# A change to a kernel

A Trainium2 kernel in raw Bass. Each change is traced through the code before it is run; then its result is given, and at the end why.

## The inputs

From the reference program:

~~~python
kernel_name = 'mk_early_fusion_embed_d1_tok_img768_r4_0c78fc'
~~~

The reference program's inputs, by name, type and shape:

~~~text
x: float32 [32, 64, 64, 3]
x_txt: int32 [32, 77]
itok_BS_0_99: int32 [32, 77]
itok_BS_1_36498: int32 [32, 77]
itok_BS_0_2047: int32 [32, 77]
fside_BS_concept_values: float32 [32, 77]
mask_BS_f1_0: float32 [32, 77]
mask_BS_i2_0: int32 [32, 77]
L0_tok_W: float32 [768, 192]
L0_tok_b: float32 [192]
L0_tok_pos_emb: float32 [16, 192]
L0_txt_concept_emb: float32 [12500, 192]
L0_txt_segment_emb: float32 [3, 192]
L0_txt_w_age: float32 [1, 16]
L0_txt_phi_age: float32 [1, 16]
L0_txt_merge_w: float32 [193, 192]
L0_txt_merge_b: float32 [192]
L0_txt_proj_w: float32 [240, 192]
L0_txt_proj_b: float32 [192]
L0_attn_W_Q: float32 [12, 192, 64]
L0_attn_b_Q: float32 [12, 64]
L0_attn_W_K: float32 [12, 192, 64]
L0_attn_b_K: float32 [12, 64]
L0_attn_W_V: float32 [12, 192, 64]
L0_attn_b_V: float32 [12, 64]
L0_attn_W_O: float32 [12, 64, 192]
L0_attn_b_O: float32 [192]
L0_ffn_ln1_g: float32 [192]
L0_ffn_ln1_b: float32 [192]
L0_ffn_qkv_w: float32 [192, 576]
L0_ffn_proj_w: float32 [192, 192]
L0_ffn_proj_b: float32 [192]
L0_ffn_ln2_g: float32 [192]
L0_ffn_ln2_b: float32 [192]
L0_ffn_gate_w: float32 [192, 8]
L0_ffn_gate_b: float32 [8]
L0_ffn_w1: float32 [8, 192, 768]
L0_ffn_b1: float32 [8, 768]
L0_ffn_w2: float32 [8, 768, 192]
L0_ffn_b2: float32 [8, 192]
~~~

## The kernel

This version passes the check below. Parts that the changes do not touch are left out, as marked.

~~~python
import math
from contextlib import ExitStack
import numpy as np
import concourse.bass as bass
from concourse import mybir
ALU = mybir.AluOpType
ACT = mybir.ActivationFunctionType
# ... lines 8 to 13 stand in the diff
HALF = D // 2
VOCAB, N_SEG, T_EMB, MAX_POS = 12500, 3, 16, 512
HEADS, DH1, DH2 = 12, 64, 16
E, FF = 8, 768
EPS = 1e-5
NEG = -1e30
TT = 112
NT = B * S_TXT // TT
assert NT * TT == B * S_TXT
PEEL = 8
PATCH, IMG = 16, 64
KP = PATCH * PATCH * 3
# ... lines 26 to 28 left out
G = 4
NG = B // G
SL = 96
GT = G * SL
UH = 4
UN = HEADS // UH
PAIRS = HEADS * DH1 // 128
SIXES = 2
TOPK = 2
ROW = D + 2
REGION = -(-(B * S + 128) // 128) * 128
# ... lines 40 to 46 stand in the diff
LP, CJ = 124, 6
NP_ = B * S // (LP * CJ)
# ... lines 49 to 54 left out
def at_least(eng, sem, value):
    if not isinstance(value, int) or value > 0:
        eng.wait_ge(sem, value)
# ... lines 58 to 60 left out
        self.has_a, self.has_b, self.has_c, self.has_n = parts_of(n)
        self.fills, self.units = fills_of(n), units_of(n)
# ... lines 63 to 71 left out
def parts_of(n):
    return n < NG, 1 <= n <= NG, n >= 2, n < NG - 1
def count_before(n, i, of, per):
    first = sum(len(of(m)) for m in range(n)) // per
# ... lines 76 to 80 left out
    a, b, _, _ = parts_of(n)
    return [(kind, g, u) for g in range(G) for u in range(UN) for kind, on in (("a", a), ("b", b)) if on]
def posts_of(n, step):
    units, found = units_of(n), []
    for lag in (LAG_PROJ + 1, LAG_PROJ):
        k = step - lag
        if 0 <= k < len(units) and units[k][2] == UN - 1:
            kind, g, _ = units[k]
            if lag == LAG_PROJ:
# ... lines 90 to 98 stand in the diff
    f += [("v", g, h) for g in range(G) for h in range(2)] if a else []
    f += [("gate",)] if c else []
    f += [(w, k) for k in range(SIXES) for w in ("q2", "k2")] + [("v2", 0), ("v2", 1)] if b else []
# ... lines 102 to 108 stand in the diff
    txt_d = dram("txt_d", [B * S_TXT, D])
    img_d = dram("img_d", [B * N_PATCH, D])
    ord_d = dram("ord_d", [B, S_TXT])
    r_d = dram("r_d", [B * S, D])
    xs_d = dram("xs_d", [XS_ROWS, ROW])
    y_d = dram("y_d", [Y_ROWS, D])
    ctx = ExitStack()
    with ctx:
        scope = [ctx]
        def sb(name, shape, dt=F32):
            return scope[0].enter_context(nc.sbuf_tensor(name, shape, dt))
        def sem(name):
# ... lines 121 to 130 stand in the diff
        b2col = sb("b2col", [HALF, 2])
        base_row = sb("base_row", [128, E])
# ... lines 133 to 140 stand in the diff
        g1col, b1col = sb("g1col", [HALF, 2]), sb("b1col", [HALF, 2])
# ... lines 142 to 144 left out
        earlier = sb("earlier", [SL, SL])
        head_rows = sb("head_rows", [HALF, HEADS // SIXES])
        neg_half = sb("neg_half", [SL, G])
# ... lines 148 to 156 stand in the diff
        runsum = sb("runsum", [SL, E])
        lns = [{"stats": sb(f"ln{k}_stats", [SL, G, 6]), "mv": sb(f"ln{k}_mv", [SL, G, 2]),
# ... lines 159 to 172 stand in the diff
        ids = sb("ids", [TT, NT], I32)
        keep = sb("keep", [TT, NT, 2])
# ... lines 175 to 197 left out
        scope[0] = attn_scope
        h_res = sb("h_res", [SL, G, D])
        n1 = sb("n1", [SL, G, D])
        y0 = sb("y0", [SL, G, D])
# ... lines 202 to 209 stand in the diff
        q2T = sb("q2T", [HALF, SIXES, GT])
# ... lines 211 to 216 left out
        z1T = sb("z1T", [128, PAIRS, SL])
        z2T = sb("z2T", [HALF, 2, SL])
# ... lines 219 to 227 stand in the diff
        scope[0] = moe_scope
        xt = sb("xt", [128, 4, ROW])
        xT = sb("xT", [HALF + 1, 2, 2, 128])
        w1_now = sb("w1_now", [HALF + 1, 2, 2, FF])
        hidT = sb("hidT", [128, 2, FF])
        y_raw = sb("y_raw", [128, 2, D])
# ... lines 234 to 240 stand in the diff
            order_chain order_stored order_loaded img_w_loaded img_sel_ready tok_staged tokT_done tok_ready ids_ready masks_ready arg_chain arg_ready sines_ready
# ... lines 242 to 252 stand in the diff
            last_chain last_out out_stored apart""".split()}
        for e in range(E):
            s[f"expert_loaded{e}"] = sem(f"expert_loaded{e}")
# ... lines 256 to 258 left out
        g_bank, s_bank, t_bank, z_bank = banks[0:2], banks[2:4], banks[4:6], banks[6:8]
# ... lines 260 to 265 left out
        def text_loads():
# ... lines 267 to 274 left out
            return pairs
        def attn_loads():
# ... lines 277 to 288 stand in the diff
                      (b1col[:], t["L0_ffn_ln1_b"].rearrange("(c p) -> p c", p=HALF)),
                      (bo_row[:], t["L0_attn_b_O"].unsqueeze(0).broadcast_to([SL, D])),
                      (pb_row[:], t["L0_ffn_proj_b"].unsqueeze(0).broadcast_to([SL, D])),
                      (gb_row[:], t["L0_ffn_gate_b"].unsqueeze(0).broadcast_to([SL, E])),
# ... lines 293 to 306 stand in the diff
            with eng.Fori(PEEL // 2, NT // 2) as i:
                for p in range(2):
                    step(i, p)
            for k in range(NT, NT + 6):
                if k == NT + 1 and before_drain:
# ... lines 312 to 324 left out
        def expert_steps(eng, step):
# ... lines 326 to 330 left out
            for k in range(NTILE // 4 * 4, NTILE + 2):
                step(k // 4, k % 4)
        def xtile_at(i, p, lag):
# ... lines 334 to 339 stand in the diff
            tile, place = at
# ... lines 341 to 347 stand in the diff
        def half_count(i, p, lag):
            return i * 2 + (p - lag) // 2
        def evacuated(eng, b, *label):
            bank, _, before = b.fill(*label)
            eng.wait_ge(s[f"fill_free{bank}"], before + 1)
        def filled(eng, b, *label):
            bank, before, _ = b.fill(*label)
            eng.wait_ge(s["fill_done"], before + 1)
            return g_bank[bank], s[f"fill_free{bank}"]
        def wait_apart(eng, sem, value):
            at_least(eng, sem, value)
            if not isinstance(value, int):
                eng.sem_inc(s["apart"], 1)
        block = ctx.enter_context(nc.Block())
        @block.sync
        def _(sp):
# ... lines 364 to 376 left out
            sp.dma_start(qrow[:].rearrange("p a b -> p (a b)"), t["quarter"].broadcast_to([TT, 3 * T_EMB])).then_inc(s["sine_rows_loaded"], 16)
            sp.wait_ge(s["order_stored"], 16)
            sp.dma_start(tok_f[:, 3, :], flat_tokens(ord_d)).then_inc(s["order_loaded"], 16)
            for to, of in attn_loads():
                sp.dma_start(to, of, allow_slow_non_contiguous=True).then_inc(s["attn_w_loaded"], 16)
# ... lines 382 to 387 stand in the diff
                sp.dma_start(h_in[0:N_PATCH, :, :], img_d.rearrange("(b s) d -> s b d", s=N_PATCH)[:, bass.ds(g * G, G), :]).then_inc(s["h_loaded"], 16)
                sp.dma_start(h_in[N_PATCH:S, :, :], txt_d.rearrange("(b s) d -> s b d", s=S_TXT)[:, bass.ds(g * G, G), :]).then_inc(s["h_loaded"], 16)
# ... lines 390 to 394 left out
            def load_first_group():
                sp.wait_ge(s["img_stored"], 64)
                for par in range(2):
                    sp.wait_ge(s[f"text_stored{par}"], 16 * (NT // 2 - 3))
                sp.wait_ge(s["attn_pool_consts"], 1)
                load_h(0)
# ... lines 401 to 432 stand in the diff
                    load_tile(*at)
# ... lines 434 to 450 left out
        def _(pool):
            links = [0]
            def link(ins):
                links[0] += 1
                ins.then_inc(s["pool_chain"], 1)
                pool.wait_ge(s["pool_chain"], links[0])
            link(pool.memset(ident[:], 0.0))
            pool.affine_select(out=ident[:], in_=ident[:], compare_op=ALU.not_equal, fill=1.0, base=0,
                               pattern=[[-1, 128]], channel_multiplier=1).then_inc(s["ident_ready"], 1)
# ... lines 460 to 464 left out
# ... lines 465 to 473 stand in the diff
            link(pool.iota(part_id[:], pattern=[[0, 1]], base=0, channel_multiplier=1, allow_small_or_imprecise_dtypes=True))
            link(pool.iota(base_row[:], pattern=[[REGION, E]], base=0, channel_multiplier=0, allow_small_or_imprecise_dtypes=True))
            pool.wait_ge(s["ids_ready"], 1)
            for tile in range(NT):
# ... lines 478 to 483 stand in the diff
            link(pool.affine_select(out=head_rows[:], in_=head_rows[:], compare_op=ALU.is_ge, fill=0.0, base=0,
                                    pattern=[[-DH2, HEADS // SIXES]], channel_multiplier=1))
            link(pool.affine_select(out=head_rows[:], in_=head_rows[:], compare_op=ALU.is_ge, fill=0.0, base=DH2 - 1,
                                    pattern=[[DH2, HEADS // SIXES]], channel_multiplier=-1))
# ... lines 488 to 494 left out
            link(pool.affine_select(out=earlier[:], in_=earlier[:], compare_op=ALU.is_gt, fill=0.0, base=0,
                                    pattern=[[1, SL]], channel_multiplier=-1))
            link(pool.affine_select(out=earlier[:], in_=earlier[:], compare_op=ALU.is_ge, fill=0.0, base=S - 1,
                                    pattern=[[0, SL]], channel_multiplier=-1))
            link(pool.memset(neg_half[:], -0.5))
            link(pool.iota(from_end[:], pattern=[[-1, E]], base=E, channel_multiplier=0, allow_small_or_imprecise_dtypes=True))
# ... lines 501 to 507 stand in the diff
                pool.wait_ge(s[f"ln{k}_var"], g + 1)
                pool.tensor_tensor(lns[k]["rstd"][:], lns[k]["var"][:], neg_half[:], ALU.pow).then_inc(s[f"ln{k}_rstd"], 1)
# ... lines 510 to 526 left out
            def scatter(b, k):
                if b.has_c and k < TOPK * G:
# ... lines 529 to 532 left out
                    pool.indirect_dma_start(out=xs_d, out_offset=bass.IndirectOffsetOnAxis(ap=posi[0:S, choice, g:g + 1], axis=0),
                                            in_=rows[0:S, choice, g, :], in_offset=None).then_inc(s["scattered"], 16)
            def residual_row(b, step):
                for label in posts_of(b.n, step):
# ... lines 537 to 545 stand in the diff
                for step in range(b.steps + 1):
# ... lines 547 to 549 left out
                if b.has_a:
                    power(1, b.i)
# ... lines 552 to 561 stand in the diff
                    wait_apart(pool, s["scattered"], (b.i - 1) * (16 * TOPK * G))
                    pool.tensor_copy(rows[:, 1, :, 0:D], rows[:, 0, :, 0:D]).then_inc(s["rows_copied"], 1)
# ... lines 564 to 573 stand in the diff
                    wait_apart(pool, s["y_ready"], tile + 1)
                    pool.indirect_dma_start(out=y_d, out_offset=bass.IndirectOffsetOnAxis(ap=xt[:, place, D:D + 1].bitcast(I32), axis=0),
                                            in_=y_row[:, place % 2, :], in_offset=None).then_inc(s[f"y_stored{place % 2}"], 16)
            expert_steps(pool, scatter_rows)
        @block.scalar
        def _(act):
# ... lines 580 to 596 left out
            def text(i, p):
                if (at := tile_at(i, p, 0)) is not None:
# ... lines 599 to 609 left out
                    act.copy(f2[:, par, D:F2W - 2], turns[:, bass.ds(tile, 1), :].rearrange("p a b -> p (a b)")).then_inc(s["sines_copied"], 1)
                if (at := tile_at(i, p, 4)) is not None:
                    tile, par = at
                    act.wait_ge(s["feat_done"], tile + 1)
# ... lines 614 to 626 stand in the diff
                act.wait_ge(s[f"text_stored{par}"], 16 * (NT // 2))
            def body(b):
                if b.has_a:
                    for k in range(PAIRS):
                        bank, free = filled(act, b, "q", k)
# ... lines 632 to 656 left out
                for step in range(b.steps):
# ... lines 658 to 666 left out
                    for label in posts_of(b.n, step):
                        if label[0] == "zT":
                            bank, free = filled(act, b, *label)
                            act.copy(z1T[:, 3 * label[2]:3 * label[2] + 3, :].rearrange("p a b -> p (a b)"), bank[:, 0:3 * SL]).then_inc(free, 1)
# ... lines 671 to 683 stand in the diff
                copy_w1(act, act.copy, 1, i, p)
# ... lines 685 to 692 left out
        def _(dve):
# ... lines 694 to 715 left out
            def link(ins):
                chain[0] += 1
                ins.then_inc(s["arg_chain"], 1)
                dve.wait_ge(s["arg_chain"], chain[0])
# ... lines 720 to 768 left out
            def stats_of(k, g, src):
# ... lines 770 to 776 left out
                dve.tensor_scalar(ln["var"][:], ln["mv"][:, :, 1], EPS, None, ALU.add).then_inc(s[f"ln{k}_var"], 1)
            def normalise(k, g, dst, src):
                ln = lns[k]
# ... lines 780 to 785 stand in the diff
                dve.wait_ge(s["attn_pool_consts"], 1)
# ... lines 787 to 792 stand in the diff
            def affine_copy(bank, free, pair, dst, scale, shift):
# ... lines 794 to 803 left out
                def link(ins):
                    n[0] += 1
                    ins.then_inc(s["route"], 1)
                    dve.wait_ge(s["route"], g * ROUTE + n[0])
# ... lines 808 to 824 left out
                link(dve.tensor_copy(rt["before"][:, 0], runsum[:]))
                for j in range(1, G):
                    link(dve.tensor_tensor(rt["before"][:, j], rt["before"][:, j - 1], rt["sel"][:, j - 1], ALU.add))
                link(dve.tensor_tensor(runsum[:], rt["before"][:, G - 1], rt["sel"][:, G - 1], ALU.add))
# ... lines 829 to 841 left out
                    link(dve.tensor_tensor(rt["at"][:], rt["pos"][:], rt[pick][:], ALU.mult))
                    link(dve.tensor_reduce(posf[:, k], rt["at"][:], AX.X, ALU.add))
                dve.tensor_copy(posi[:], posf[:]).then_inc(s["pos_ready"], 1)
                assert n[0] == ROUTE, n[0]
            def body(b):
# ... lines 847 to 859 left out
                for step in range(b.steps):
# ... lines 861 to 879 left out
                    for label in posts_of(b.n, step):
                        if label[0] == "wo":
# ... lines 882 to 885 left out
                            dve.tensor_tensor(h_res[:, g], bank[0:SL, 0:D], h_res[:, g], ALU.add).then_inc(free, 1)
                        if label[0] == "pj":
                            g = label[1]
                            bank, free = filled(dve, b, *label)
                            if g == 0:
# ... lines 891 to 896 stand in the diff
                if b.has_b:
# ... lines 898 to 912 left out
            def link(ins):
                links[0] += 1
                ins.then_inc(s["tables"], 1)
                dve.wait_ge(s["tables"], links[0])
# ... lines 917 to 923 stand in the diff
            link(dve.tensor_scalar(tb["nt"][:], tb["whole"][:], 1.0, None, ALU.max))
# ... lines 925 to 942 stand in the diff
# ... lines 943 to 950 left out
            def expert(i, p):
                if (at := xtile_at(i, p, -1)) is not None:
                    features(at[0], at[1] % 2)
# ... lines 954 to 960 stand in the diff
                    at_least(dve, s[f"y_stored{place % 2}"], half_count(i, p, 1) * 16)
                    dve.tensor_scalar(y_row[:, place % 2, :], y_raw[:, place % 2, :], xt[:, place, D + 1:D + 2], None, ALU.mult).then_inc(s["y_ready"], 1)
# ... lines 963 to 971 left out
        def _(pe):
# ... lines 973 to 1026 left out
            def turn_pair(bank, src, pair):
                for j in range(2):
# ... lines 1029 to 1034 stand in the diff
                for pair in range(2):
                    turn_pair(g_bank[pair], n0, pair).then_inc(s["fill_done"], 1)
            text_steps(pe, text, first_turns)
            pe.wait_ge(s["gelu_done"], NT)
# ... lines 1039 to 1044 stand in the diff
                for other in reads:
                    if b.fill(*other)[0] != bank:
                        evacuated(pe, b, *other)
                return g_bank[bank]
            def body(b):
                if b.has_a:
# ... lines 1051 to 1060 stand in the diff
                    for pair in range(2):
                        turn_pair(open_fill(b, "h2T", pair), rows[:, 0], pair).then_inc(s["fill_done"], 1)
                if b.has_b:
                    pe.wait_ge(s["ln2_norm"], b.i * G)
                    for pair in range(2):
                        turn_pair(open_fill(b, "yT", pair), y0, pair).then_inc(s["fill_done"], 1)
                if b.has_a:
# ... lines 1068 to 1076 stand in the diff
                    for g in range(G):
                        for c in range(2):
                            ins = pe.matmul(bank[0:SL, g * E:(g + 1) * E], h2T[:, c, g * SL:(g + 1) * SL], wgate[:, c, :], start=c == 0, stop=c == 1)
                    ins.then_inc(s["fill_done"], 1)
# ... lines 1081 to 1099 left out
                for step in range(b.steps):
# ... lines 1101 to 1136 left out
                    for label in posts_of(b.n, step):
# ... lines 1138 to 1144 left out
                        elif what == "z2T":
# ... lines 1146 to 1151 stand in the diff
                        else:
# ... lines 1153 to 1162 stand in the diff
            pe.wait_ge(s["moe_ones"], 2)
            def turn_rows(tile, place, loads):
                pe.wait_ge(s[f"xt_loaded{place}"], loads * 16)
# ... lines 1166 to 1170 left out
            def expert(i, p):
                tile = i * 4 + p
                if xtile_at(i, p, 0) is not None:
                    pe.wait_ge(s["xT_ready"], tile + 1)
                    for h in range(2):
                        pe.wait_ge(s[f"w1_copied{h}"], tile + 1)
                        at_least(pe, s[f"hid_ready{h}"], tile)
                        for j in range(3):
                            first = (3 * h + j) * 128
# ... lines 1180 to 1183 left out
                if (at := xtile_at(i, p, -1)) is not None:
# ... lines 1185 to 1197 stand in the diff
L0_tok_pos_emb L0_txt_concept_emb L0_txt_segment_emb L0_txt_w_age L0_txt_phi_age L0_txt_merge_w L0_txt_merge_b L0_txt_proj_w
# ... lines 1199 to 1222 left out
~~~

## The check

Each version is built for the chip and then run in the instruction-level simulator with its race detector on. The run must end, and the outputs must be finite and agree with the reference within bounds. A version can fail by a data race, a semaphore race, a deadlock, NaN or inf, wrong values, a read of memory that it has not written, or a refusal by the build. The simulator fills memory that was never written with NaN and refuses most reads of bytes that still belong to an earlier tile.

## Change 1, to the kernel above

~~~diff
--- before.py
+++ after.py
@@ -8,6 +8,7 @@
 AX = mybir.AxisListType
 F32 = mybir.dt.float32
 I32 = mybir.dt.int32
+F32R = mybir.dt.float32r
 B, S_TXT, N_PATCH = 32, 77, 16
 S = S_TXT + N_PATCH
 D = 192
@@ -40,7 +41,6 @@
 SLOTS = TOPK * B * S
 NTILE = -(-SLOTS // 128) + E - 1 + (-(-SLOTS // 128) + E - 1) % 2
 W_COLS = 2 * FF + FF // 128 * D + D
-SPACER = 4140
 SPARE = NTILE - SLOTS // 128 + 1
 XS_ROWS = E * REGION + SPARE * 128
 Y_ROWS = SLOTS + (E + SPARE) * 128
@@ -90,9 +90,11 @@
                 found += [("zT", g, 0), ("zT", g, 1)] if kind == "a" else [("z2T", g)]
             else:
                 found += [("wo", g)] if kind == "a" else [("pj", g)]
+    if parts_of(n)[3] and step == len(units) + 1:
+        found += [("nT", 0), ("nT", 1)]
     return found
 def fills_of(n):
-    a, b, c, nxt = parts_of(n)
+    a, b, c, _ = parts_of(n)
     f = [(w, k) for k in range(PAIRS) for w in ("q", "k")] if a else []
     f += [("h2T", 0), ("h2T", 1)] if c else []
     f += [("yT", 0), ("yT", 1)] if b else []
@@ -102,7 +104,7 @@
     f += [("rank",)] if c else []
     for step in range(len(units_of(n)) + LAG_PROJ + 2):
         f += posts_of(n, step)
-    return f + ([("nT", 0), ("nT", 1)] if nxt else [])
+    return f
 def program(nc, t, out):
     def dram(name, shape):
         return nc.dram_tensor(name, shape, F32, kind="Internal").ap()
@@ -121,10 +123,12 @@
             return ctx.enter_context(nc.semaphore(name))
         banks = [ctx.enter_context(nc.psum_tensor(f"bank{k}", [128, 512], F32)) for k in range(8)]
         ident = sb("ident", [128, 128])
-        zero_rows = sb("zero_rows", [128, E + SPARE, ROW])
-        tail_at = sb("tail_at", [128, E], I32)
+        zero_rows = sb("zero_rows", [128, max(E, SPARE), ROW])
+        tail_row = sb("tail_row", [1, E], I32)
+        rows = sb("rows", [SL, TOPK, G, ROW])
+        posi = sb("posi", [SL, TOPK, G], I32)
         counts = sb("counts", [128, E])
-        tile_place = sb("tile_place", [1, NTILE], I32)
+        tile_expert = sb("tile_expert", [1, NTILE], I32)
         tile_row = sb("tile_row", [1, NTILE], I32)
         ones_first = sb("ones_first", [SL, 128])
         g2col = sb("g2col", [HALF, 2])
@@ -133,8 +137,9 @@
         part_id = sb("part_id", [128, 1])
         weights_scope = ctx.enter_context(ExitStack())
         scope[0] = weights_scope
-        wq, wk_, wo = sb("wq", [HALF, 2, HEADS * DH1]), sb("wk", [HALF, 2, HEADS * DH1]), sb("wo", [128, PAIRS, D])
-        wv = sb("wv", [HALF + 1, 2, HEADS * DH1])
+        (wq_hi, wq_lo), (wk_hi, wk_lo), (wv_hi, wv_lo) = (
+            [sb(f"{n}_{part}", [HALF + more, 2, HEADS * DH1]) for part in ("hi", "lo")] for n, more in (("wq", 0), ("wk", 0), ("wv", 1)))
+        wo = sb("wo", [128, PAIRS, D])
         bq, bk = sb("bq", [128, PAIRS]), sb("bk", [128, PAIRS])
         wqkv2, wp2 = sb("wqkv2", [HALF, 2, 3 * D]), sb("wp2", [HALF, 2, D])
         wgate = sb("wgate", [HALF, 2, E])
@@ -148,9 +153,7 @@
         from_end = sb("from_end", [SL, E])
         dest0 = sb("dest0", [SL, G, TOPK])
         h_in = sb("h_in", [SL, G, D])
-        n0 = sb("n0", [SL, G, D])
         nT = sb("nT", [HALF + 1, 2, GT])
-        kbd = sb("kbd", [128, PAIRS, G, 2, SL])
         v1 = sb("v1", [SL, G, HEADS, DH1 + 1])
         k2bd = sb("k2bd", [HALF, HEADS, G, SL])
         v2 = sb("v2", [SL, G, HEADS, DH2 + 1])
@@ -159,14 +162,26 @@
                 "var": sb(f"ln{k}_var", [SL, G]), "rstd": sb(f"ln{k}_rstd", [SL, G])} for k in range(4)]
         tb = {n: sb(f"tb_{n}", [1, E]) for n in ("x", "up", "whole", "nt", "end", "jump", "one")}
         tt_ = {n: sb(f"tt_{n}", [1, NTILE]) for n in ("t", "e", "s")}
+        image_scope = ctx.enter_context(ExitStack())
+        scope[0] = image_scope
+        xpatch = sb("xpatch", [128, 4, KP])
+        w_img = sb("w_img", [128, KP // 128, D])
+        patchT = sb("patchT", [128, 2, KP // 128, 128])
+        img_h = sb("img_h", [128, 4, D])
+        image_scope.close()
+        whole_scope = ctx.enter_context(ExitStack())
+        scope[0] = whole_scope
+        wq, wk_, wv = sb("wq", [HALF, 2, HEADS * DH1]), sb("wk", [HALF, 2, HEADS * DH1]), sb("wv", [HALF + 1, 2, HEADS * DH1])
+        whole_scope.close()
+        scope[0] = weights_scope
+        kbd = sb("kbd", [128, PAIRS, G, 2, SL])
+        nT_lo = sb("nT_lo", [HALF, 2, GT])
+        n0 = sb("n0", [SL, G, D])
+        filler = sb("filler", [128, 4 * KP + KP // 128 * D + 2 * KP + 4 * D - PAIRS * G * 2 * SL - 2 * GT - G * D])
         text_scope = ctx.enter_context(ExitStack())
         scope[0] = text_scope
-        xpatch = sb("xpatch", [128, 4, KP])
-        w_img = sb("w_img", [128, KP // 128, D])
         img_add = sb("img_add", [N_PATCH + 1, D])
         img_sel = sb("img_sel", [N_PATCH + 1, 128])
-        patchT = sb("patchT", [128, 2, KP // 128, 128])
-        img_h = sb("img_h", [128, 4, D])
         tok_i = sb("tok_i", [NT, 4, TT], I32)
         tok_f = sb("tok_f", [NT, 7, TT])
         tok = sb("tok", [TT, 7, NT])
@@ -202,8 +217,6 @@
         n1_pb = sb("n1_pb", [SL, G, D])
         h_keep = sb("h_keep", [SL, G, D])
         x2 = sb("x2", [SL, G, D])
-        r_out = sb("r_out", [SL, G, D])
-        rows = sb("rows", [SL, TOPK, G, ROW])
         yT = sb("yT", [HALF, 2, GT])
         h2T = sb("h2T", [HALF, 2, GT])
         qT = sb("qT", [128, PAIRS, GT])
@@ -219,9 +232,8 @@
         rt = {n: sb(f"rt_{n}", [SL, G, E]) for n in ("logit", "eq", "mark", "pick1", "rest", "pick2", "sel", "before", "pos", "at")}
         rc = {n: sb(f"rc_{n}", [SL, G]) for n in ("m1", "i1", "m2", "i2", "gap", "ex", "den", "w1", "w2")}
         posf = sb("posf", [SL, TOPK, G])
-        posi = sb("posi", [SL, TOPK, G], I32)
-        past = sb("past", [1, NTILE, E])
-        jumps = sb("jumps", [1, NTILE, E])
+        q_flat = qT[0:1].rearrange("p a b -> p (a b)")
+        past, jumps = (q_flat[:, k * NTILE * E:(k + 1) * NTILE * E].rearrange("p (t e) -> p t e", e=E) for k in range(2))
         attn_scope.close()
         weights_scope.close()
         moe_scope = ctx.enter_context(ExitStack())
@@ -234,7 +246,6 @@
         y_row = sb("y_row", [128, 2, D])
         last_r, last_ya = sb("last_r", [LP, NP_, CJ, D]), sb("last_ya", [LP, NP_, CJ, D])
         last_yb = sb("last_yb", [LP, 2, CJ, D])
-        spacer = sb("spacer", [128, SPACER])
         experts_w = sb("experts_w", [128, E, W_COLS])
         moe_scope.close()
         s = {n: sem(n) for n in """vco_loaded tokens_loaded sine_rows_loaded text_w_loaded img_loaded
@@ -242,11 +253,11 @@
             f1_cols_ready gathered_first gathered_rest ident_ready pool_chain pool_consts attn_pool_consts
             patchT_done patchT_out img_done img_ready img_stored
             f1_ready f1T_done f1T_ready merge_done blend_half merged sines_copied f2T_done f2T_ready feat_done gelu_done seg_chain text_ready
-            text_stored0 text_stored1 attn_w_loaded attn_vec_ready
+            text_stored0 text_stored1 attn_w_loaded attn_vec_ready qkv_w_loaded weights_split nT_hi
             h_loaded res_ready keep_ready n1pb_ready
             fill_done fill_free0 fill_free1 score_done score_out smax_done shifted exp_done et_done et_out pv_done zinv_done z_out
             r_ready r_stored route gap_ready ex_ready pos_ready rows_copied scattered runsum_ready counts_done tables
-            tables_ready tails_stored spare_stored attn_end moe_ones
+            tables_ready tails_stored0 tails_stored1 spare_stored zero_rows_ready attn_end moe_ones
             xt_loaded0 xt_loaded1 xt_loaded2 xt_loaded3 xT_done xT_ready up_done0 up_done1 w1_copied0 w1_copied1 hid_ready0 hid_ready1
             down_done y_biased y_ready y_stored0 y_stored1
             r_loaded0 r_loaded1 r_loaded2 r_loaded3 ya_loaded0 ya_loaded1 ya_loaded2 ya_loaded3 yb_loaded0 yb_loaded1
@@ -277,12 +288,9 @@
             pairs = []
             for c in range(2):
                 rows_c = slice(c * HALF, (c + 1) * HALF)
-                for to, name in ((wq, "L0_attn_W_Q"), (wk_, "L0_attn_W_K"), (wv, "L0_attn_W_V")):
-                    pairs.append((to[0:HALF, c, :].rearrange("p (h e) -> p h e", h=HEADS), t[name][:, rows_c, :].rearrange("h d e -> d h e")))
                 pairs += [(wqkv2[:, c, :], t["L0_ffn_qkv_w"][rows_c, :]), (wp2[:, c, :], t["L0_ffn_proj_w"][rows_c, :]),
                           (wgate[:, c, :], t["L0_ffn_gate_w"][rows_c, :])]
-            pairs += [(wv[HALF:HALF + 1, 1, :], t["L0_attn_b_V"].rearrange("h e -> (h e)").unsqueeze(0)),
-                      (wo[:], t["L0_attn_W_O"].rearrange("h e d -> (h e) d").rearrange("(c p) d -> p c d", p=128)),
+            pairs += [(wo[:], t["L0_attn_W_O"].rearrange("h e d -> (h e) d").rearrange("(c p) d -> p c d", p=128)),
                       (bq[:], t["L0_attn_b_Q"].rearrange("h e -> (h e)").rearrange("(c p) -> p c", p=128)),
                       (bk[:], t["L0_attn_b_K"].rearrange("h e -> (h e)").rearrange("(c p) -> p c", p=128)),
                       (g1col[:], t["L0_ffn_ln1_g"].rearrange("(c p) -> p c", p=HALF)),
@@ -293,14 +301,20 @@
                       (g2col[:], t["L0_ffn_ln2_g"].rearrange("(c p) -> p c", p=HALF)),
                       (b2col[:], t["L0_ffn_ln2_b"].rearrange("(c p) -> p c", p=HALF))]
             return pairs
+        def qkv_loads():
+            pairs = [(wv[HALF:HALF + 1, 1, :], t["L0_attn_b_V"].rearrange("h e -> (h e)").unsqueeze(0))]
+            for c in range(2):
+                for to, name in ((wq, "L0_attn_W_Q"), (wk_, "L0_attn_W_K"), (wv, "L0_attn_W_V")):
+                    pairs.append((to[0:HALF, c, :].rearrange("p (h e) -> p h e", h=HEADS), t[name][:, c * HALF:(c + 1) * HALF, :].rearrange("h d e -> d h e")))
+            return pairs
         def expert_loads(e):
-            cols = experts_w[:, E - 1 - e]
+            cols = experts_w[:, e]
             return [(cols[0:HALF, 0:2 * FF].rearrange("p (c f) -> p c f", c=2), t["L0_ffn_w1"][e].rearrange("(c p) f -> p c f", p=HALF)),
                     (cols[HALF:HALF + 1, 0:2 * FF].rearrange("p (c f) -> p c f", c=2), t["L0_ffn_b1"][e:e + 1, :].unsqueeze(1).broadcast_to([1, 2, FF])),
                     (cols[:, 2 * FF:2 * FF + FF // 128 * D].rearrange("p (c d) -> p c d", d=D), t["L0_ffn_w2"][e].rearrange("(c p) d -> p c d", p=128)),
                     (cols[:, W_COLS - D:], t["L0_ffn_b2"][e:e + 1, :].broadcast_to([128, D]))]
-        def expert_cols(place, first, count):
-            return experts_w[:, bass.ds(place, 1), first:first + count].rearrange("p a b -> p (a b)")
+        def expert_cols(e, first, count):
+            return experts_w[:, bass.ds(e, 1), first:first + count].rearrange("p a b -> p (a b)")
         def text_steps(eng, step, before_drain=None):
             for k in range(PEEL):
                 step(k // 2, k % 2)
@@ -334,6 +348,12 @@
             if isinstance(i, int) and not 0 <= 4 * i + p - lag < NTILE:
                 return None
             return i * 4 + (p - lag), (p - lag) % 4
+        def store_tails(eng, k):
+            eng.wait_ge(s["tables_ready"], 1)
+            eng.wait_ge(s["zero_rows_ready"], 1)
+            for e in range(k, E, 2):
+                row = eng.value_load(tail_row[0:1, e:e + 1], min_val=0, max_val=E * REGION - 128)
+                eng.dma_start(xs_d[bass.ds(row, 128), :], zero_rows[:, e, :]).then_inc(s[f"tails_stored{k}"], 16)
         def copy_w1(eng, copy, h, i, p):
             if (at := xtile_at(i, p, -1)) is None:
                 return
@@ -341,7 +361,7 @@
             if isinstance(tile, int) and tile <= 4:
                 for e in range(tile, tile + 1 if tile < 4 else E):
                     eng.wait_ge(s[f"expert_loaded{e}"], 16 * len(expert_loads(e)))
-            now = eng.value_load(tile_place[0:1, bass.ds(tile, 1)], min_val=0, max_val=E - 1)
+            now = eng.value_load(tile_expert[0:1, bass.ds(tile, 1)], min_val=0, max_val=E - 1)
             at_least(eng, s[f"up_done{h}"], tile - 1)
             half = slice(h * (FF // 2), (h + 1) * (FF // 2))
             copy(w1_now[:, place % 2, :, half], expert_cols(now, 0, 2 * FF)[0:HALF + 1].rearrange("p (c f) -> p c f", c=2)[:, :, half]).then_inc(s[f"w1_copied{h}"], 1)
@@ -382,6 +402,9 @@
             for k in range(4):
                 sp.wait_ge(s["img_ready"], k + 1)
                 sp.dma_start(img_d[k * 128:(k + 1) * 128, :], img_h[:, k, :]).then_inc(s["img_stored"], 16)
+            sp.wait_ge(s["img_stored"], 64)
+            for to, of in qkv_loads():
+                sp.dma_start(to, of).then_inc(s["qkv_w_loaded"], 16)
             def load_h(g):
                 at_least(sp, s["ln0_norm"], g * G)
                 at_least(sp, s["res_ready"], g)
@@ -401,32 +424,33 @@
             text_steps(sp, store_text, load_first_group)
             for par in range(2):
                 sp.wait_ge(s[f"text_stored{par}"], 16 * (NT // 2))
-            for to, of in expert_loads(0):
-                sp.dma_start(to, of).then_inc(s["expert_loaded0"], 16)
             def body(b):
                 if b.has_n:
                     load_h(b.i + 1)
                 if b.has_b:
                     g = b.i - 1
                     sp.wait_ge(s["r_ready"], (g + 1) * G)
-                    sp.dma_start(r_d.rearrange("(b s) d -> s b d", s=S)[:, bass.ds(g * G, G), :], r_out[0:S, :, :]).then_inc(s["r_stored"], 16)
+                    sp.dma_start(r_d.rearrange("(b s) d -> s b d", s=S)[:, bass.ds(g * G, G), :], h_keep[0:S, :, :]).then_inc(s["r_stored"], 16)
             attn_bodies(sp, body)
+            store_tails(sp, 0)
             sp.wait_ge(s["attn_end"], 1)
             sp.wait_ge(s["r_stored"], 16 * NG)
-            sp.wait_ge(s["scattered"], 16 * TOPK * B)
+            def load_expert(e):
+                for to, of in expert_loads(e):
+                    sp.dma_start(to, of).then_inc(s[f"expert_loaded{e}"], 16)
+            load_expert(0)
+            load_expert(1)
             def pieces(a, k):
                 return a.rearrange("(p j) d -> p j d", p=LP)[:, k * CJ:(k + 1) * CJ, :]
-            sp.wait_ge(s["tails_stored"], 16 * E)
+            sp.wait_ge(s["scattered"], 16 * TOPK * B)
+            for k in range(2):
+                sp.wait_ge(s[f"tails_stored{k}"], 16 * (E // 2))
             sp.wait_ge(s["spare_stored"], 16)
             def load_tile(tile, place):
                 row = sp.value_load(tile_row[0:1, bass.ds(tile, 1)], min_val=0, max_val=XS_ROWS - 128)
                 sp.dma_start(xt[:, place, :], xs_d[bass.ds(row, 128), :]).then_inc(s[f"xt_loaded{place}"], 16)
             for k in range(2):
                 load_tile(k, k)
-            def load_expert(e):
-                for to, of in expert_loads(e):
-                    sp.dma_start(to, of).then_inc(s[f"expert_loaded{e}"], 16)
-            load_expert(1)
             def load_ahead(i, p):
                 if (at := xtile_at(i, p, -2)) is not None:
                     at_least(sp, s[f"y_stored{p % 2}"], half_count(i, p, 0) * 16)
@@ -465,9 +489,8 @@
             pool.tensor_copy(img_sel[0:N_PATCH, :].rearrange("p (a b) -> p a b", b=N_PATCH),
                              ident[0:N_PATCH, 0:N_PATCH].unsqueeze(1).broadcast_to([N_PATCH, 128 // N_PATCH, N_PATCH])).then_inc(s["img_sel_ready"], 1)
             link(pool.memset(zero_rows[:], 0.0))
-            link(pool.iota(zero_rows[:, :, D:D + 1].bitcast(I32), pattern=[[128, E + SPARE], [0, 1]], base=SLOTS, channel_multiplier=1))
-            pool.dma_start(xs_d[E * REGION:XS_ROWS, :].rearrange("(j p) w -> p j w", p=128),
-                           zero_rows[:, E:, :]).then_inc(s["spare_stored"], 16)
+            link(pool.iota(zero_rows[:, :, D:D + 1].bitcast(I32), pattern=[[128, max(E, SPARE)], [0, 1]], base=SLOTS + E * 128, channel_multiplier=1))
+            pool.dma_start(xs_d[E * REGION:XS_ROWS, :].rearrange("(j p) w -> p j w", p=128), zero_rows[:, 0:SPARE, :]).then_inc(s["spare_stored"], 16)
             link(pool.memset(ones_first[:], 1.0))
             link(pool.affine_select(out=ones_first[:], in_=ones_first[:], compare_op=ALU.is_ge, fill=0.0, base=S - 1,
                                     pattern=[[0, 128]], channel_multiplier=-1))
@@ -478,6 +501,16 @@
                 name = "gathered_first" if tile < PEEL else "gathered_rest"
                 pool.indirect_dma_start(out=f1all[:, tile, 0:D], out_offset=None, in_=t["L0_txt_concept_emb"],
                                         in_offset=bass.IndirectOffsetOnAxis(ap=ids[:, tile:tile + 1], axis=0)).then_inc(s[name], 16)
+            pool.wait_ge(s["spare_stored"], 16)
+            pool.iota(zero_rows[:, :, D:D + 1].bitcast(I32), pattern=[[128, max(E, SPARE)], [0, 1]], base=SLOTS, channel_multiplier=1).then_inc(s["zero_rows_ready"], 1)
+            pool.wait_ge(s["qkv_w_loaded"], 16 * len(qkv_loads()))
+            for whole, high, low in ((wq, wq_hi, wq_lo), (wk_, wk_hi, wk_lo), (wv, wv_hi, wv_lo)):
+                link(pool.tensor_copy(high[0:HALF].bitcast(F32R), whole[0:HALF]))
+                link(pool.tensor_tensor(low[0:HALF].bitcast(F32R), whole[0:HALF], high[0:HALF], ALU.subtract))
+            bias, high, low = (w[HALF:HALF + 1, 1, :] for w in (wv, wv_hi, wv_lo))
+            link(pool.tensor_copy(high.bitcast(F32R), bias))
+            pool.tensor_tensor(low.bitcast(F32R), bias, high, ALU.subtract).then_inc(s["weights_split"], 1)
+            pool.wait_ge(s["weights_split"], 1)
             link(pool.memset(h_in[:], 0.0))
             link(pool.memset(kbd[:], 0.0))
             link(pool.memset(head_rows[:], 1.0))
@@ -501,7 +534,8 @@
             link(pool.iota(dest0[:], pattern=[[B * S, TOPK], [S, G]], base=0, channel_multiplier=1, allow_small_or_imprecise_dtypes=True))
             link(pool.iota(tt_["t"][:], pattern=[[1, NTILE]], base=0, channel_multiplier=0, allow_small_or_imprecise_dtypes=True))
             link(pool.memset(runsum[:], 0.0))
-            link(pool.memset(nT[HALF:HALF + 1, 1, :], 1.0))
+            link(pool.tensor_copy(nT[HALF:HALF + 1, 1, :].bitcast(F32R).rearrange("p (a b) -> p a b", b=128),
+                                  ones_first[0:1, :].unsqueeze(1).broadcast_to([1, GT // 128, 128])))
             link(pool.memset(v1[:, :, :, DH1:DH1 + 1], 1.0))
             pool.memset(v2[:, :, :, DH2:DH2 + 1], 1.0).then_inc(s["attn_pool_consts"], 1)
             def power(k, g):
@@ -537,9 +571,7 @@
                     if label[0] == "pj":
                         g = label[1]
                         evacuated(pool, b, "pj", g)
-                        if g == 0:
-                            at_least(pool, s["r_stored"], (b.i - 1) * 16)
-                        pool.tensor_tensor(r_out[:, g], x2[:, g], h_keep[:, g], ALU.add).then_inc(s["r_ready"], 1)
+                        pool.tensor_tensor(h_keep[:, g], x2[:, g], h_keep[:, g], ALU.add).then_inc(s["r_ready"], 1)
             def body(b):
                 if b.has_n:
                     power(0, b.i + 1)
@@ -552,10 +584,11 @@
                 if b.has_b:
                     power(3, b.i - 1)
                 if b.has_a:
+                    power(2, b.i)
                     evacuated(pool, b, "wo", G - 1)
-                    wait_apart(pool, s["r_ready"], b.i * G)
+                    if b.has_b:
+                        wait_apart(pool, s["r_stored"], b.i * 16)
                     pool.tensor_copy(h_keep[:], h_res[:]).then_inc(s["keep_ready"], 1)
-                    power(2, b.i)
                     pool.tensor_tensor(n1_pb[:], n1[:], pb_row[:].unsqueeze(1).broadcast_to([SL, G, D]), ALU.add).then_inc(s["n1pb_ready"], 1)
                 if b.has_b:
                     pool.wait_ge(s["ln3_norm"], b.i * G)
@@ -564,10 +597,6 @@
                 if b.has_n:
                     next_residual(b.i + 1)
             attn_bodies(pool, body)
-            pool.wait_ge(s["tables_ready"], 1)
-            for e in range(E):
-                pool.indirect_dma_start(out=xs_d, out_offset=bass.IndirectOffsetOnAxis(ap=tail_at[:, e:e + 1], axis=0),
-                                        in_=zero_rows[:, e, :], in_offset=None).then_inc(s["tails_stored"], 16)
             def scatter_rows(i, p):
                 if (at := xtile_at(i, p, 1)) is not None:
                     tile, place = at
@@ -614,13 +643,13 @@
                     at_least(act, s["text_ready"], tile - 1)
                     act.activation(gelu[:, par, :], banks[6 + par][0:TT, 0:D], ACT.Gelu).then_inc(s["gelu_done"], 1)
             def copy_nT(bank, pair):
-                return act.copy(nT[0:HALF, :, pair * 2 * SL:(pair + 1) * 2 * SL].rearrange("p c (g t) -> p c g t", g=2),
+                return act.copy(nT[0:HALF].bitcast(F32R)[:, :, pair * 2 * SL:(pair + 1) * 2 * SL].rearrange("p c (g t) -> p c g t", g=2),
                                 bank[0:HALF, 0:4 * SL].rearrange("p (g c t) -> p c g t", g=2, c=2))
             def first_nT():
                 act.wait_ge(s["attn_pool_consts"], 1)
                 for pair in range(2):
                     act.wait_ge(s["fill_done"], pair + 1)
-                    copy_nT(g_bank[pair], pair).then_inc(s[f"fill_free{pair}"], 1)
+                    copy_nT(g_bank[pair], pair).then_inc(s["nT_hi"], 1)
             text_steps(act, text, first_nT)
             act.wait_ge(s["attn_vec_ready"], 1)
             for par in range(2):
@@ -671,13 +700,12 @@
                         if label[0] == "z2T":
                             bank, free = filled(act, b, *label)
                             act.copy(z2T[:].rearrange("p a b -> p (a b)"), bank[0:HALF, 0:2 * SL]).then_inc(free, 1)
-                if b.has_n:
-                    for pair in range(2):
-                        bank, free = filled(act, b, "nT", pair)
-                        copy_nT(bank, pair).then_inc(free, 1)
+                        if label[0] == "nT":
+                            bank, free = filled(act, b, *label)
+                            copy_nT(bank, label[1]).then_inc(s["nT_hi"], 1)
             attn_bodies(act, body)
+            store_tails(act, 1)
             act.wait_ge(s["attn_end"], 1)
-            act.wait_ge(s["scattered"], 16 * TOPK * B)
             act.wait_ge(s["r_stored"], 16 * NG)
             def expert(i, p):
                 tile = i * 4 + p
@@ -780,6 +808,12 @@
                 dve.wait_ge(s[f"ln{k}_rstd"], g + 1)
                 for j in range(G):
                     dve.tensor_scalar(dst[:, j], src[:, j], ln["mv"][:, j, 0:1], ln["rstd"][:, j:j + 1], ALU.subtract, ALU.mult).then_inc(s[f"ln{k}_norm"], 1)
+            def rest_nT(bank, pair, copies):
+                dve.wait_ge(s["nT_hi"], copies)
+                at = slice(pair * 2 * SL, (pair + 1) * 2 * SL)
+                return dve.tensor_tensor(nT_lo[:].bitcast(F32R)[:, :, at].rearrange("p c (g t) -> p c g t", g=2),
+                                         bank[0:HALF, 0:4 * SL].rearrange("p (g c t) -> p c g t", g=2, c=2),
+                                         nT[0:HALF, :, at].rearrange("p c (g t) -> p c g t", g=2), ALU.subtract)
             def first_norm():
                 dve.wait_ge(s["attn_w_loaded"], 16 * len(attn_loads()))
                 dve.tensor_scalar(bq[:], bq[:], DH1 ** -0.5, None, ALU.mult).then_inc(s["attn_vec_ready"], 1)
@@ -787,6 +821,8 @@
                 dve.wait_ge(s["h_loaded"], 32)
                 stats_of(0, 0, h_in)
                 normalise(0, 0, n0, h_in)
+                for pair in range(2):
+                    rest_nT(g_bank[pair], pair, pair + 1).then_inc(s[f"fill_free{pair}"], 1)
             text_steps(dve, text, first_norm)
             for par in range(2):
                 dve.wait_ge(s[f"text_stored{par}"], 16 * (NT // 2))
@@ -891,6 +927,9 @@
                                 dve.wait_ge(s["n1pb_ready"], b.i)
                                 at_least(dve, s["r_ready"], (b.i - 1) * G)
                             dve.tensor_tensor(x2[:, g], bank[0:SL, 0:D], n1_pb[:, g], ALU.add).then_inc(free, 1)
+                        if label[0] == "nT":
+                            bank, free = filled(dve, b, *label)
+                            rest_nT(bank, label[1], (b.i + 1) * 2 + label[1] + 1).then_inc(free, 1)
                 if b.has_a:
                     evacuated(dve, b, "wo", G - 1)
                     stats_of(1, b.i, h_res)
@@ -917,7 +956,7 @@
             link(dve.memset(tb["one"][:], 1.0))
             dve.wait_ge(s["counts_done"], 1)
             link(dve.tensor_copy(counts[:], s_bank[0][:, 0:E]))
-            link(dve.scalar_tensor_tensor(tail_at[:], counts[:], part_id[:, 0:1], base_row[:], ALU.add, ALU.add))
+            link(dve.tensor_tensor(tail_row[:], counts[0:1, :], base_row[0:1, :], ALU.add))
             link(dve.tensor_scalar(tb["x"][:], counts[0:1, :], 1 / 128, 127 / 256, ALU.mult, ALU.add))
             link(dve.tensor_scalar(tb["up"][:], tb["x"][:], MAGIC, None, ALU.add))
             link(dve.tensor_scalar(tb["whole"][:], tb["up"][:], -MAGIC, None, ALU.add))
@@ -925,18 +964,16 @@
             link(dve.tensor_tensor_scan(tb["end"][:], tb["one"][:], tb["nt"][:], 0.0, ALU.mult, ALU.add))
             link(dve.tensor_scalar(tb["jump"][:], tb["nt"][:], -128.0, float(REGION), ALU.mult, ALU.add))
             w54 = [1, NTILE, E]
-            link(dve.tensor_tensor(past[:], tt_["t"][:].unsqueeze(2).broadcast_to(w54), tb["end"][:].unsqueeze(1).broadcast_to(w54), ALU.is_ge))
-            link(dve.tensor_reduce(tt_["e"][:], past[:], AX.X, ALU.add))
-            link(dve.tensor_scalar(tt_["e"][:], tt_["e"][:], float(E - 1), None, ALU.min))
-            link(dve.tensor_scalar(tile_place[:], tt_["e"][:], -1.0, float(E - 1), ALU.mult, ALU.add))
-            link(dve.tensor_tensor(jumps[:], past[:], tb["jump"][:].unsqueeze(1).broadcast_to(w54), ALU.mult))
-            link(dve.tensor_reduce(tt_["s"][:], jumps[:], AX.X, ALU.add))
+            link(dve.tensor_tensor(past, tt_["t"][:].unsqueeze(2).broadcast_to(w54), tb["end"][:].unsqueeze(1).broadcast_to(w54), ALU.is_ge))
+            link(dve.tensor_reduce(tt_["e"][:], past, AX.X, ALU.add))
+            link(dve.tensor_scalar(tile_expert[:], tt_["e"][:], float(E - 1), None, ALU.min))
+            link(dve.tensor_tensor(jumps, past, tb["jump"][:].unsqueeze(1).broadcast_to(w54), ALU.mult))
+            link(dve.tensor_reduce(tt_["s"][:], jumps, AX.X, ALU.add))
             link(dve.scalar_tensor_tensor(tile_row[:], tt_["t"][:], 128.0, tt_["s"][:], ALU.mult, ALU.add))
             dve.memset(tb["x"][:], 0.0).then_inc(s["tables_ready"], 1)
             dve.wait_ge(s["tables_ready"], 1)
             dve.memset(tb["up"][:], 0.0).then_inc(s["attn_end"], 1)
             dve.wait_ge(s["attn_end"], 1)
-            dve.wait_ge(s["scattered"], 16 * TOPK * B)
             dve.wait_ge(s["r_stored"], 16 * NG)
             for k in range(2):
                 dve.memset(xT[HALF:HALF + 1, k, 1, :], 1.0).then_inc(s["moe_ones"], 1)
@@ -954,7 +991,7 @@
                 copy_w1(dve, dve.tensor_copy, 0, i, p)
                 if (at := xtile_at(i, p, 1)) is not None:
                     tile, place = at
-                    e = dve.value_load(tile_place[0:1, bass.ds(tile, 1)], min_val=0, max_val=E - 1)
+                    e = dve.value_load(tile_expert[0:1, bass.ds(tile, 1)], min_val=0, max_val=E - 1)
                     dve.wait_ge(s["down_done"], tile + 1)
                     dve.tensor_tensor(y_raw[:, place % 2, :], banks[6 + place % 2][:, 0:D], expert_cols(e, W_COLS - D, D), ALU.add).then_inc(s["y_biased"], 1)
                     dve.wait_ge(s["y_biased"], tile + 1)
@@ -1029,6 +1066,10 @@
                     for c in range(2):
                         ins = pe.transpose(bank[0:HALF, (2 * j + c) * SL:(2 * j + c + 1) * SL], src[:, 2 * pair + j, c * HALF:(c + 1) * HALF], ident[0:SL, 0:SL])
                 return ins
+            def in_parts(to, products, first, last):
+                for k, (a, b) in enumerate(products):
+                    ins = pe.matmul(to, a.bitcast(F32R), b.bitcast(F32R), start=first and k == 0, stop=last and k == len(products) - 1)
+                return ins
             def first_turns():
                 pe.wait_ge(s["f1T_ready"], NT)
                 pe.wait_ge(s["ln0_norm"], G)
@@ -1039,6 +1080,7 @@
             pe.wait_ge(s["attn_w_loaded"], 16 * len(attn_loads()))
             pe.wait_ge(s["attn_pool_consts"], 1)
             pe.wait_ge(s["attn_vec_ready"], 1)
+            pe.wait_ge(s["weights_split"], 1)
             def open_fill(b, *label, reads=()):
                 bank, _, before = b.fill(*label)
                 pe.wait_ge(s[f"fill_free{bank}"], before)
@@ -1051,10 +1093,12 @@
                     for bank in range(2):
                         pe.wait_ge(s[f"fill_free{bank}"], b.bank_fills_before)
                     for k in range(PAIRS):
-                        for w, weight in (("q", wq), ("k", wk_)):
+                        cols = slice(k * 128, (k + 1) * 128)
+                        for w, high, low in (("q", wq_hi, wq_lo), ("k", wk_hi, wk_lo)):
                             bank = open_fill(b, w, k)
                             for c in range(2):
-                                ins = pe.matmul(bank[:, 0:GT], weight[:, c, k * 128:(k + 1) * 128], nT[0:HALF, c, :], start=c == 0, stop=c == 1)
+                                ins = in_parts(bank[:, 0:GT], [(high[:, c, cols], nT[0:HALF, c, :]), (low[:, c, cols], nT[0:HALF, c, :]),
+                                                               (high[:, c, cols], nT_lo[:, c, :])], c == 0, c == 1)
                             ins.then_inc(s["fill_done"], 1)
                 if b.has_c:
                     pe.wait_ge(s["ln3_norm"], (b.i - 1) * G)
@@ -1068,9 +1112,11 @@
                     for g in range(G):
                         for h in range(2):
                             bank = open_fill(b, "v", g, h)
+                            own, cols = slice(g * SL, (g + 1) * SL), slice(h * 6 * DH1, (h + 1) * 6 * DH1)
                             for c in range(2):
-                                ins = pe.matmul(bank[0:SL, 0:6 * DH1], nT[0:HALF + c, c, g * SL:(g + 1) * SL], wv[0:HALF + c, c, h * 6 * DH1:(h + 1) * 6 * DH1],
-                                                start=c == 0, stop=c == 1)
+                                rows_c = slice(0, HALF + c)
+                                ins = in_parts(bank[0:SL, 0:6 * DH1], [(nT[rows_c, c, own], wv_hi[rows_c, c, cols]), (nT[rows_c, c, own], wv_lo[rows_c, c, cols]),
+                                                                       (nT_lo[:, c, own], wv_hi[0:HALF, c, cols])], c == 0, c == 1)
                             ins.then_inc(s["fill_done"], 1)
                 if b.has_c:
                     bank = open_fill(b, "gate", reads=[("h2T", 0), ("h2T", 1)])
@@ -1146,6 +1192,9 @@
                             pe.wait_ge(s["z_out"], b.units_before + b.units.index(("b", g, UN - 1)) + 1)
                             for c in range(2):
                                 ins = pe.transpose(bank[0:HALF, c * SL:(c + 1) * SL], z2[:, g % 2, c * HALF:(c + 1) * HALF], ident[0:SL, 0:SL])
+                        elif what == "nT":
+                            pe.wait_ge(s["ln0_norm"], (b.i + 2) * G)
+                            ins = turn_pair(bank, n0, g)
                         elif what == "wo":
                             for c in range(PAIRS):
                                 ins = pe.matmul(bank[0:SL, 0:D], z1T[:, c, :], wo[:, c, :], start=c == 0, stop=c == PAIRS - 1)
@@ -1153,10 +1202,6 @@
                             for c in range(2):
                                 ins = pe.matmul(bank[0:SL, 0:D], z2T[:, c, :], wp2[:, c, :], start=c == 0, stop=c == 1)
                         ins.then_inc(s["fill_done"], 1)
-                if b.has_n:
-                    pe.wait_ge(s["ln0_norm"], (b.i + 2) * G)
-                    for pair in range(2):
-                        turn_pair(open_fill(b, "nT", pair), n0, pair).then_inc(s["fill_done"], 1)
             attn_bodies(pe, body)
             pe.wait_ge(s["route"], NG * ROUTE)
             pe.matmul(s_bank[0][:, 0:E], ones_first[:], runsum[:], start=True, stop=True).then_inc(s["counts_done"], 1)
@@ -1185,13 +1230,13 @@
                     turn_rows(*at, i + (1 if p < 3 else 2))
                 if xtile_at(i, p, 1) is not None:
                     par = (p - 1) % 2
-                    place = pe.value_load(tile_place[0:1, bass.ds(tile - 1, 1)], min_val=0, max_val=E - 1)
+                    e = pe.value_load(tile_expert[0:1, bass.ds(tile - 1, 1)], min_val=0, max_val=E - 1)
                     for h in range(2):
                         pe.wait_ge(s[f"hid_ready{h}"], tile)
                     at_least(pe, s["y_biased"], tile - 2)
                     for c in range(FF // 128):
                         ins = pe.matmul(banks[6 + par][:, 0:D], hidT[:, par, c * 128:(c + 1) * 128],
-                                        expert_cols(place, 2 * FF + c * D, D), start=c == 0, stop=c == FF // 128 - 1)
+                                        expert_cols(e, 2 * FF + c * D, D), start=c == 0, stop=c == FF // 128 - 1)
                     ins.then_inc(s["down_done"], 1)
             expert_steps(pe, expert)
 _INS = """x x_txt itok_BS_0_99 itok_BS_1_36498 itok_BS_0_2047 fside_BS_concept_values mask_BS_f1_0 mask_BS_i2_0 L0_tok_W L0_tok_b
~~~

### Trace

**Step 1, the hunks in order.**
- Constants: `F32R` is added and `SPACER` removed.
- `posts_of`/`fills_of`: the `nT` fills move from the end of the list to step `len(units) + 1`.
- Outer tiles: `zero_rows` shrinks, `tail_row` replaces `tail_at`, `rows` and `posi` move to the outer scope, `tile_expert` replaces `tile_place`.
- Weights: Q, K and V become hi/lo pairs.
- Scopes: image tiles, then whole weights, then `kbd`, `nT_lo`, `n0`, `filler` share one region.
- Attention: `r_out` goes; `past` and `jumps` become views of `qT`.
- MoE: no spacer, and expert order becomes `e`.
- Semaphores: `qkv_w_loaded`, `weights_split`, `nT_hi`, `tails_stored0/1`, `zero_rows_ready`.
- Loads: `qkv_loads` after the images; `expert_loads(0)` moves after `attn_end`.
- Pool: second iota, weight split, ones row by copy, residual in `h_keep`, `power(2)` earlier.
- ACT/DVE: `nT` is evacuated in two parts; several waits on `scattered` go.
- PE: `in_parts` with three products, and `nT` turned inside the posts.

**Step 2, the shared region, in floats per partition.**
KP = 768. Images: `xpatch` 3072, `w_img` 1152, `patchT` 1536, `img_h` 768, total 6528. Whole weights take 3·1536 = 4608. `kbd` takes 6·4·2·96 = 4608, `nT_lo` 768, `n0` 768, so `filler` is 384 and the sum is again 6528. Text tiles therefore start past every image tile.

Can a weight load hit live image data? SP waits `img_stored` 64, four stores of 16, each after `img_ready`; those stores follow the matmuls that read `patchT` and `w_img`. `kbd` is memset only after `weights_split`, whose increment follows the linked copies. DVE writes `n0` and `nT_lo` after `attn_pool_consts` and `h_loaded`, both behind the image stores. The region is ordered.

**Step 3, unwritten bytes in the split.**
`wv` row 96 is loaded only for c = 1. The split covers rows 0:96 for both c, then row 96 for c = 1. PE uses `rows_c = slice(0, HALF + c)`, so c = 0 reads 96 rows and c = 1 reads 97. The third product uses `nT_lo[:, c, own]` with `wv_hi[0:HALF, ...]`, 96 rows each. Every byte read has a writer. The wait of 16·7 = 112 matches seven loads.

**Step 4, operand forms.**
Matmul operands bitcast to F32R are written through F32R views: the splits, `copy_nT`, `rest_nT` and the ones row. The ones source is `ones_first[0:1]`, all 1, as [1, 3, 128], and GT = 384 fits. That Pool copy goes from partition 0 to 96; both are quadrant starts, but the Trainium skill does not expressly state whether Pool may shift partitions. It stays a small risk. `rest_nT` has one PSUM input and one SBUF input, within the VectorE limit. Group flags: start only at c = 0, k = 0; stop only at c = 1, k = 2.

**Step 5, `nT` counts and banks.**
First group: ACT makes `nT_hi` 1 and 2; DVE waits 1 and 2. Body 0: DVE waits 3 and 4; body 3: 9 and 10; last body with a successor, 6 (NG = 8): 15 and 16. ACT makes two per body, so all agree.

Do ACT and DVE read one bank together? DVE waits for the ACT copy, and `fill_free` comes only from DVE. Does the early copy overwrite `nT` under Q, K or V? Those matmuls precede the transposes on PE; the Trainium skill's TensorE page says matmuls complete in program order, and both evacuations wait on `fill_done`. The next body opens with `b.bank_fills_before` on both banks, so `nT_lo` is complete before its first read.

**Step 6, deadlock around the new post.**
PE waits `ln0_norm` at (b.i + 2)·G within the steps. Pool issues `power(0, b.i + 1)` at the top of its body, before the steps. The DVE lines that normalise are left out; their place before the steps is not shown. `load_h(n + 1)` depends on the previous body only.

In the text drain, DVE now blocks in `first_norm` on `nT_hi`, hence on PE's `f1T_ready` NT. The producing lines are left out. PE, ACT and DVE all stop at k = NT + 1, and DVE already had to wait there for `h_loaded`, which needs tiles through NT − 7 stored. No printed line closes a cycle.

**Step 7, `h_keep` in place.**
In body n Pool adds group n − 1 into `h_keep`, and SP stores it after `r_ready` n·G. Pool then waits `r_stored` n·16 before copying `h_res`: 16 at n = 1, 64 at n = 4, 112 at n = 7. Body 8 has no copy. `power(2)` before that wait needs only DVE's statistics; the DVE lines between are left out.

**Step 8, spare and tail rows.**
SLOTS = 5952, NTILE = 54, SPARE = 9, so `zero_rows` has nine blocks. The first iota starts at SLOTS + 1024 for the spare store. Pool waits `spare_stored` before the second iota at SLOTS, so the DMA has finished reading. Tail maximum: 7·3200 + 2976 = 25376, below 25472; 2976 + 128 = 3104 stays inside a region of 3200. Tail and scattered rows are disjoint. SP waits 64 on each tail semaphore, plus `scattered`, before loading tiles.

**Step 9, removed waits on `scattered`.**
ACT and DVE may now enter the MoE phase while scatters read `rows` and `posi`. Both tiles are in the outer scope, not under MoE tiles. SP's expert loads wait `attn_end` and `r_stored` 128, which cover the attention tiles through PE's count, DVE's tables and Pool's final residual. `past` and `jumps` need 864 of `qT`'s 2304 floats, and `counts_done` follows PE's last `qT` read.

**Step 10, space and experts.**
The attention total cannot be formed, since tiles are left out. MoE without the spacer is about 165 KB plus small outer tiles, well inside the limit. The expert index is `tile_expert` at all uses, and loads go to `experts_w[:, e]`.

**Step 11, weighing.**
No fault was established. The riskiest new access is the overwriting of `nT` and `nT_lo` inside the steps; PE completion order with `filled` closes the write side, and `b.bank_fills_before` closes the next read. The unseen text lags and the partition-shifting copy keep some doubt. The forecast is a pass.

Verdict before the run: it passes the check (chance of passing: 76 in 100).

### Result

The version failed with a data race.

~~~text
RaceCondition: Serialization hazard (Pool instruction with Q7 core 6 reading SBUF partitions 96-111 then Pool instruction with Q7 core 0 reading SBUF partitions 96-111): the earlier instruction completes at semaphore $119 >= 128 and engine Pool has only waited for $119 >= 0 when the current instruction issues; two Q7 cores both reading, or both writing, the same 16 SBUF partitions at the same time can corrupt data and hang the Pool engine (seen on trn2 hardware). Make the Pool engine wait for the earlier instruction's completion before it issues the current one.
Earlier instruction:
I-570 :  PL DMACopy out=[dt.float32@f1all_set+1358:[[4268, 112], [1, 192]]] in=[dt.float32@in_L0_txt_concept_emb_set:[[192, 12500], [1, 192]], dt.int32@ids_set+7:[[22, 112], [1, 1]], R[Pool_last_index_568]] queue=qPoolDynamic mode=Copy oob_is_err=True cce_op=AluOpType.bypass single_packet=False ant_dge_precooked=False  update:S[gathered_first]+=16
Current instruction:
I-628 :  PL TensorCopy wait:S[pool_chain]>=14 out=[dt.float32r@wv_hi_set+148224:[[1536, 1], [1, 768]]] in=[dt.float32@wv_set+148224:[[1536, 1], [1, 768]]]  update:S[pool_chain]++1
~~~

## Trying a fix

I-570 is the eighth gather: `ids_set+7` is tile 7, its increment brings `gathered_first` ($119) to 128, and Pool has waited for 0. Its 112 index rows use core 6 for partitions 96-111. I-628 is change 1's `link(pool.tensor_copy(high.bitcast(F32R), bias))`. Cores count from its start partition, 96, so core 0 reads those partitions. The `pool_chain` wait for 14 does not cover the gather. The 14 gathers of `gathered_rest` have the same gap. The second `iota` on `zero_rows` has it for writes: core 6 writes 96-111, only `zero_rows_ready` reports it, and the bias copy writes partition 96 with core 0. Pool must wait for 16·8, 16·14 and 1. Just before the bias row suffices, since the copies on `0:HALF` use cores 0 to 5 on their own partitions.

~~~diff
--- before.py
+++ after.py
@@ -508,4 +508,7 @@
                 link(pool.tensor_copy(high[0:HALF].bitcast(F32R), whole[0:HALF]))
                 link(pool.tensor_tensor(low[0:HALF].bitcast(F32R), whole[0:HALF], high[0:HALF], ALU.subtract))
+            pool.wait_ge(s["gathered_first"], 16 * PEEL)
+            pool.wait_ge(s["gathered_rest"], 16 * (NT - PEEL))
+            pool.wait_ge(s["zero_rows_ready"], 1)
             bias, high, low = (w[HALF:HALF + 1, 1, :] for w in (wv, wv_hi, wv_lo))
             link(pool.tensor_copy(high.bitcast(F32R), bias))
~~~

All 22 gathers and the second `iota` are then complete before core 0 touches partitions 96-111. The counts are full totals of increments issued earlier on Pool, and the gathers need only `ids_ready`, so no cycle should arise. Later full-height writes such as the `kbd` memset already follow `weights_split`. The risk is a fault hidden behind this one: an unlinked instruction in the left-out Pool lines, or the attention and expert phases, which the run never reached. Chance of passing: 70 in 100.

The patched version passed the check.

The pass confirms that the waits for 128 and 224 cure the fault, though not each wait alone; the patched version was not run on a chip. The third wait adds no order that the code lacked. The claim that the second `iota` has the same gap is false: each core takes its instructions in order and a Pool compute instruction completes only when all eight cores have signalled, so the linked `0:HALF` copies already put the `iota` behind Pool's `pool_chain` waits. Given up is overlap of the gathers with the bias split and what follows.

## Why change 1 failed

The rule comes from the message: two Q7 cores both reading, or both writing, the same 16 partitions need a completion wait between them, whatever the tensors. On trn2 the hazard is real and can corrupt data or hang Pool; how often this schedule would overlap was not run. Before the change, the printed Pool instruction starting at partition 96, `pool.memset(nT[HALF:HALF + 1, 1, :], 1.0)`, only wrote, so it did not pair with the gathers' reads.

The trace in hindsight. Step 3 fell short, though its statements hold. It visited "then row 96 for c = 1" but checked only who had written those bytes, not which Q7 core handles them or what Pool still had in flight.

Step 4 came near. It noted a Pool copy "from partition 0 to 96" for the ones row and left a "small risk", but asked about legality rather than core numbering, and did not apply the question to the `wv` row.

The printed code held the facts, though the core rule came with the message. The gathers end in `.then_inc(s[name], 16)` with no printed Pool wait on either semaphore before the split; the patched version supplies both. Step 8 examined Pool's `spare_stored` wait just after those gathers and did not see that the gathers lacked one.

Step 11's "No fault was established" and its choice of `nT` as the riskiest access follow from that gap. The sums recount correctly: 6528 floats, 112, 16, 25376 and 864.

To carry over. When a change adds a Pool compute instruction, count its Q7 cores from the start partition of the operand, and do the same for the earlier ones: the two differ when the start partitions differ. Then look for earlier Pool instructions, indirect DMAs reading their index tile included, that read (or write, if it writes) those partitions through another core without a completion wait between.
